# A change to a kernel

A Trainium2 kernel in Tile for eight cores. Each change is traced through the code before it is run; then its result is given, and at the end why.

## The inputs

From the reference program:

~~~python
kernel_name = 'mk_cond_seq_d2_seqx_r8_b1f871'
~~~

The reference program's inputs, by name, type and shape, before any split over the cores:

~~~text
x: bfloat16 [2, 512, 128]
cond_1024: bfloat16 [2, 128]
L0_cond_norm1_w: bfloat16 [128]
L0_cond_film1_w: bfloat16 [128, 256]
L0_cond_film1_b: bfloat16 [256]
L0_cond_q_w: bfloat16 [128, 128]
L0_cond_q_b: bfloat16 [128]
L0_cond_k_w: bfloat16 [128, 128]
L0_cond_k_b: bfloat16 [128]
L0_cond_v_w: bfloat16 [128, 128]
L0_cond_v_b: bfloat16 [128]
L0_cond_proj_w: bfloat16 [128, 128]
L0_cond_proj_b: bfloat16 [128]
L0_cond_norm2_w: bfloat16 [128]
L0_cond_film2_w: bfloat16 [128, 256]
L0_cond_film2_b: bfloat16 [256]
L0_cond_mlp_w1: bfloat16 [128, 512]
L0_cond_mlp_b1: bfloat16 [512]
L0_cond_mlp_w2: bfloat16 [512, 128]
L0_cond_mlp_b2: bfloat16 [128]
L1_cond_W_ada: bfloat16 [128, 128]
L1_cond_b_ada: bfloat16 [128]
L1_cond_ln1_g: bfloat16 [128]
L1_cond_ln1_b: bfloat16 [128]
L1_cond_Wqkv: bfloat16 [3072, 128]
L1_cond_qn_g: bfloat16 [64]
L1_cond_qn_b: bfloat16 [64]
L1_cond_kn_g: bfloat16 [64]
L1_cond_kn_b: bfloat16 [64]
L1_cond_Wout: bfloat16 [128, 1024]
L1_cond_mlp_g: bfloat16 [128]
L1_cond_mlp_b: bfloat16 [128]
L1_cond_Wgate: bfloat16 [8, 128]
L1_cond_fc1s: bfloat16 [8, 512, 128]
L1_cond_b1s: bfloat16 [8, 512]
L1_cond_fc2s: bfloat16 [8, 128, 512]
L1_cond_b2s: bfloat16 [8, 128]
~~~

## The kernel

This version passes the check below. Lines that stand in the diff are not repeated here, as marked.

~~~python
from concourse import mybir
import concourse.bass as bass
from concourse.masks import make_identity
F32 = mybir.dt.float32
F16 = mybir.dt.float16
BF = mybir.dt.bfloat16
AF = mybir.ActivationFunctionType
ALU = mybir.AluOpType
AX = mybir.AxisListType
# ... lines 10 to 16 stand in the diff
        "cond_1024": ("core_a", None),
        "L1_cond_Wout": (None, ("core_b", "hbm")),
        "L1_cond_fc1s": (("core_a", "core_b", "hbm"), None, None),
        "L1_cond_fc2s": (("core_a", "core_b", "hbm"), None, None),
    }
def all_gather(tc, every, mine):
    with tc.collective(replica_groups=GROUPS, shared_outs=[every[:]], sems=1) as cc:
        (recv,) = cc.sems
        inc = cc.remote_dma_broadcast_einops(every[:], mine[:], remote_sem=recv, repeat="R p f -> S p R f")
        cc.wait_inc(recv, inc, acquire=[every[:]])
def all_to_all(tc, got, give):
    with tc.collective(replica_groups=GROUPS, shared_outs=[got[:]], sems=1) as cc:
        (recv,) = cc.sems
        inc = cc.remote_dma_broadcast_einops(got[:], give[:], remote_sem=recv, rearrange="R P S F -> S P R F")
        cc.wait_inc(recv, inc, acquire=[got[:]])
def kernel(tc, ins, outs):
    with tc.manual_schedule(engines={ENG.Activation, ENG.PE, ENG.DVE}):
        body(tc, ins, outs)
def body(tc, ins, outs):
    nc = tc.nc
    out = outs[0]
    I0 = lambda n: ins["L0_cond_" + n]
    I1 = lambda n: ins["L1_cond_" + n]
    V, S, T, G, SP = nc.vector, nc.scalar, nc.tensor, nc.gpsimd, nc.sync
    r1 = lambda ap, n=1: ap.rearrange("(a d) -> a d", a=n)
    with tc.sbuf_pool(name="sb", bufs=1) as sb, tc.psum_pool(name="pw", bufs=1) as pw:
        def tl(shape, dt, name):
            return sb.tile(shape, dt, name=name)
        def scratch(shape, dt=F32):
            return pw.tile(list(shape), dt, name="w", tag="w", bufs=1)
        S.preload_act_table_set(NLE)
        wz = tl([128, 512], BF, "wz")
        V.memset(wz[:], 0.0)
        def warm(n, cols=512):
            w = scratch([128, 512])
            for _ in range(n):
                T.matmul(w[:, 0:cols], lhsT=wz[:, 0:128], rhs=wz[:, 0:cols], start=True, stop=True)
        ld = lambda o, i: SP.dma_start(out=o, in_=i)
        lg = lambda o, i: G.dma_start(out=o, in_=i)
        xall = tl([128, 4, 128], BF, "xall")
        vA = tl([4, 128], BF, "vA")
        vB0 = tl([2, 128], BF, "vB0")
        vB = tl([7, 128], BF, "vB")
        vC = tl([8, 128], BF, "vC")
        f1w = tl([128, 256], BF, "f1w")
        f2w = tl([128, 256], BF, "f2w")
        qkvw = tl([128, 3, 128], BF, "qkvw")
        projw = tl([128, 128], BF, "projw")
        projb = tl([1, 128], BF, "projb")
        w1b = tl([128, 512], BF, "w1b")
        w2b = tl([128, 4, 128], BF, "w2b")
        mlpb2 = tl([1, 128], BF, "mlpb2")
        fc1 = tl([128, 4, 128], BF, "fc1")
        fc2 = tl([128, 512], BF, "fc2")
        wq3 = tl([128, 3, 2, 128], BF, "wq3")
# ... lines 72 to 79 stand in the diff
        lg(vA[3:4, :], ins["cond_1024"][:, :])
        lg(vA[0:1, :], r1(I0("norm1_w")))
        ld(f1w[:], I0("film1_w")[:, :])
        ld(vA[1:3, :], r1(I0("film1_b"), 2))
        ld(qkvw[:, 0, :], I0("q_w")[:, :])
        ld(qkvw[:, 1, :], I0("k_w")[:, :])
        lg(vB0[0:1, :], r1(I0("q_b")))
        lg(vB0[1:2, :], r1(I0("v_b")))
        ld(qkvw[:, 2, :], I0("v_w")[:, :])
        ld(projw[:], I0("proj_w")[:, :])
        lg(projb[:], r1(I0("proj_b")))
        ld(fc1[:], I1("fc1s")[0].rearrange("(c p) d -> p c d", p=128))
        ld(fc2[:], I1("fc2s")[0])
        ld(f2w[:], I0("film2_w")[:, :])
        ld(w1b[:], I0("mlp_w1")[:, :])
        lg(vB[0:1, :], r1(I0("norm2_w")))
        lg(vB[1:3, :], r1(I0("film2_b"), 2))
        lg(vB[3:7, :], r1(I0("mlp_b1"), 4))
        ld(w2b[:], I0("mlp_w2").rearrange("(c p) d -> p c d", p=128))
        lg(mlpb2[:], r1(I0("mlp_b2")))
        pid = SP.partition_id()
        grp = SP.snap(pid % 4)
# ... lines 102 to 107 stand in the diff
            ld(
                wq3[:, c, :, :],
                I1("Wqkv")[bass.ds(grp * 256 + c * 1024, 256), :].rearrange("(j p) d -> p j d", p=128),
            )
        lg(vC[0:1, :], r1(I1("b_ada")))
        lg(vC[1:2, :], r1(I1("ln1_g")))
        lg(vC[2:3, :], r1(I1("ln1_b")))
        ld(wout[:], I1("Wout")[:, :].rearrange("d (j p) -> d j p", j=2))
        ld(wada[:], I1("W_ada")[:, :])
        ld(wgate[:], I1("Wgate")[:, :])
        for i, n in enumerate(["qn_g", "qn_b", "kn_g"]):
            (lg if i == 0 else ld)(
                vC[3 + i : 4 + i, :].rearrange("a (r d) -> a r d", r=2),
                r1(I1(n)).unsqueeze(1).broadcast_to([1, 2, 64]),
# ... lines 122 to 129 stand in the diff
        V.memset(eps5[:], 1e-5)
        onesr = tl([1, 128], BF, "onesr")
        V.memset(onesr[:], 1.0)
        onesc = tl([128, 1], BF, "onesc")
        V.memset(onesc[:], 1.0)
        blk2 = tl([128, 2], F16, "blk2")
        V.memset(blk2[:], 0.0)
        V.memset(blk2[0:64, 0:1], 1.0)
        V.memset(blk2[64:128, 1:2], 1.0)
# ... lines 139 to 145 stand in the diff
        G.memset(give[:], 0.0)
        def rsqrt(dst, src, scale, eps):
            S.activation(dst, src, AF.Ln, scale=scale, bias=eps[0 : dst.shape[0], :])
            S.activation(dst, dst, AF.Exp, scale=-0.5)
        x1 = tl([128, 128], F32, "x1")
        mine = tl([128, 128], F16, "mine")
        every = tl([128, 8, 128], F16, "every")
        eT = tl([128, 1024], BF, "eT")
        eW = tl([128, 8, 1024], BF, "eW")
        wqk = tl([128, 4, 128], F16, "wqk")
        M1 = tl([128, 4, 136], F16, "M1")
        qg = tl([128, 2], F32, "qg")
        waT = tl([128, 136], F32, "waT")
        x1T = tl([128, 128], F32, "x1T")
        with tc.psum_pool(name="ps0", bufs=1) as ps0:
            def pt(shape=(128, 512), dt=F32):
                return ps0.tile(list(shape), dt, name="p", tag="p", bufs=7)
            warm(3)
            ss = tl([128, 5], F32, "ss")
            rs = tl([128, 5], F32, "rs")
            sqj = tl([128, 5, 128], F32, "sqj")
            xo = xall[:, bass.ds(vgrp, 1), :].rearrange("p a d -> p (a d)")
            V.scalar_tensor_tensor(sqj[:, 4, :], xo, 1.0, xo, op0=ALU.mult, op1=ALU.mult, accum_out=ss[:, 4:5])
            rsqrt(rs[:, 4:5], ss[:, 4:5], 1.0 / 128, eps6)
            xT = tl([128, 4, 128], F32, "xT")
            xtp = pt([128, 4, 128], BF)
            for b in range(4):
                T.transpose(xtp[:, b, :], xall[:, b, :], idb[:])
            for b in range(4):
                if b < 2:
                    S.activation(sqj[:, b, :], xall[:, b, :], AF.Square, accum_out=ss[:, b : b + 1])
                else:
                    V.scalar_tensor_tensor(
                        sqj[:, b, :], xall[:, b, :], 1.0, xall[:, b, :], op0=ALU.mult, op1=ALU.mult,
                        accum_out=ss[:, b : b + 1],
                    )
            rsqrt(rs[:, 0:4], ss[:, 0:4], 1.0 / 128, eps6)
            xn0 = tl([128, 128], F32, "xn0")
            V.tensor_scalar(xn0[:], xo, rs[:, 4:5], None, op0=ALU.mult)
            def columns(rows, n, name):
                p = pt([128, 16], BF)
                T.transpose(p[:, 0:n], rows[:], idb[0:n, 0:n])
                c = tl([128, n], F32, name)
                V.tensor_copy(c[:], p[:, 0:n])
                return c, p
            AB = tl([128, 4], F32, "AB")
            def film(j, w, nw, fb):
                fps = pt([128, 2])
                T.matmul(fps[:, 0:1], lhsT=w[:, 0:128], rhs=condb[:], start=True, stop=True)
                T.matmul(fps[:, 1:2], lhsT=w[:, 128:256], rhs=condb[:], start=True, stop=True)
                V.tensor_tensor(AB[:, 2 * j : 2 * j + 2], fps[:], fb, op=ALU.add)
                V.tensor_scalar(
                    AB[:, 2 * j : 2 * j + 1], AB[:, 2 * j : 2 * j + 1], 1.0, nw, op0=ALU.add, op1=ALU.mult
                )
            warm(4, 256)
            pA = pt([128, 16], BF)
            T.transpose(pA[:, 0:4], vA[:], idb[0:4, 0:4])
            condb = tl([128, 1], BF, "condb")
            V.tensor_copy(condb[:], pA[:, 3:4])
            cA = tl([128, 4], F32, "cA")
            V.tensor_copy(cA[:], pA[:, 0:4])
            hop = pt([128, 128])
            T.transpose(hop[:], xn0[:], idf[:])
            wps = pt([128, 2, 128], BF)
            for i in range(2):
                T.transpose(wps[:, i, :], qkvw[:, i, :], idb[:])
            wT = tl([128, 2, 128], BF, "wT")
            V.tensor_copy(wT[:], wps[:])
            film(0, f1w, cA[:, 0:1], cA[:, 1:3])
            hTo = tl([128, 128], F32, "hTo")
            V.tensor_scalar(hTo[:], hop[:], AB[:, 0:1], AB[:, 1:2], op0=ALU.mult, op1=ALU.add)
            gps = pt([128, 128])
            T.matmul(gps[:], lhsT=wT[:, 0, :], rhs=wT[:, 1, :], start=True, stop=True)
            Gw = tl([128, 128], F32, "Gw")
            S.copy(Gw[:], gps[:])
            V.tensor_copy(xT[:], xtp[:])
            rrp = pt([128, 4, 128])
            for b in range(4):
                T.transpose(rrp[:, b, :], rs[:, b : b + 1].broadcast_to([128, 128]), idf[:])
            rrow = tl([128, 512], F32, "rrow")
            S.copy(rrow[:], rrp[:].rearrange("p a d -> p (a d)"))
            warm(2, 256)
            pB0 = pt([128, 16], BF)
            T.transpose(pB0[:, 0:2], vB0[:], idb[0:2, 0:2])
            vcb = tl([128, 2], BF, "vcb")
            V.tensor_copy(vcb[:], pB0[:, 0:2])
            qps = pt([128, 128])
            T.matmul(qps[:], lhsT=Gw[:], rhs=hTo[:], start=True, stop=True)
            bqp = pt([128, 1])
            T.matmul(bqp[:], lhsT=wT[:, 1, :], rhs=vcb[:, 0:1], start=True, stop=True)
            bq = tl([128, 1], F32, "bq")
            V.tensor_copy(bq[:], bqp[:])
            qT = tl([128, 128], F32, "qT")
            V.tensor_scalar(qT[:], qps[:], bq[:], AB[:, 0:1], op0=ALU.add, op1=ALU.mult)
            wps2 = pt([128, 128], BF)
            T.transpose(wps2[:], qkvw[:, 2, :], idb[:])
            wvT = tl([128, 128], BF, "wvT")
            V.tensor_copy(wvT[:], wps2[:])
            warm(1, 256)
            sps = pt([128, 512])
            T.matmul(sps[:], lhsT=qT[:], rhs=xT[:].rearrange("p a d -> p (a d)"), start=True, stop=True)
            mps0 = pt([128, 128])
            T.matmul(mps0[:], lhsT=wvT[:], rhs=projw[:], start=True, stop=True)
            vbb = tl([128, 128], BF, "vbb")
            V.tensor_copy(vbb[:], vcb[:, 1:2].broadcast_to([128, 128]))
            Bb = tl([128, 128], F32, "Bb")
            V.tensor_copy(Bb[:], AB[:, 1:2].broadcast_to([128, 128]))
            AM = tl([128, 2, 128], F32, "AM")
            S.activation(AM[:, 0, :], mps0[:], AF.Copy, scale=AB[:, 0:1])
            S.copy(AM[:, 1, :], mps0[:])
            up0 = pt([128, 4, 128])
            for b in range(4):
                T.matmul(up0[:, b, :], lhsT=xT[:, b, :], rhs=AM[:, 0, :], start=True, stop=True)
            cps = pt([128, 128])
            T.matmul(cps[:], lhsT=vbb[:], rhs=projw[:], start=True, stop=False)
            T.matmul(cps[:], lhsT=onesr[:], rhs=projb[:], start=False, stop=False)
            T.matmul(cps[:], lhsT=Bb[:], rhs=AM[:, 1, :], start=False, stop=True)
            sc0 = 128.0 ** -0.5
            ssb = tl([128, 512], F32, "ssb")
            mx = tl([128, 1], F32, "mx")
            V.tensor_tensor_reduce(
                out=ssb[:], in0=sps[:], in1=rrow[:], op0=ALU.mult, op1=ALU.max, scale=1.0, scalar=-3.0e38,
                accum_out=mx[:],
            )
            V.tensor_scalar(mx[:], mx[:], -sc0, None, op0=ALU.mult)
            p0 = tl([128, 4, 128], F32, "p0")
            den0 = tl([128, 1], F32, "den0")
            S.activation(p0[:].rearrange("p a d -> p (a d)"), ssb[:], AF.Exp, scale=sc0, bias=mx[:], accum_out=den0[:])
            U = tl([128, 4, 128], F32, "U")
            V.tensor_copy(U[:], up0[:])
# ... lines 276 to 284 stand in the diff
                    src = fc1[:, c, :] if half == 0 else fc2[:, c * 128 : (c + 1) * 128]
                    T.transpose(ep[:, c, :], src, idb[:])
                V.tensor_copy(eT[:, 512 * half : 512 * half + 512], ep[:].rearrange("p a d -> p (a d)"))
            all_gather(tc, eW, eT)
            pps = [pt([128, 2, 128]), pt([128, 2, 128])]
            pT = tl([128, 4, 128], F32, "pT")
            for b in range(4):
                T.transpose(pps[b % 2][:, b // 2, :], p0[:, b, :], idf[:])
            for b in range(4):
                if b % 2 == 0:
                    V.tensor_scalar(pT[:, b, :], pps[0][:, b // 2, :], rs[:, b : b + 1], None, op0=ALU.mult)
                else:
                    S.activation(pT[:, b, :], pps[1][:, b // 2, :], AF.Copy, scale=rs[:, b : b + 1])
            rd0 = tl([128, 1], F32, "rd0")
            V.reciprocal(rd0[:], den0[:])
            ops = pt([128, 128])
            for b in range(4):
                T.matmul(ops[:], lhsT=pT[:, b, :], rhs=U[:, b, :], start=(b == 0), stop=(b == 3))
            x1a = tl([128, 128], F32, "x1a")
            V.scalar_tensor_tensor(x1a[:], ops[:], rd0[:], xc[:], op0=ALU.mult, op1=ALU.add)
            ss2 = tl([128, 1], F32, "ss2")
            V.scalar_tensor_tensor(sqj[:, 0, :], x1a[:], 1.0, x1a[:], op0=ALU.mult, op1=ALU.mult, accum_out=ss2[:])
            w1f = tl([128, 512], F32, "w1f")
            V.tensor_copy(w1f[:], w1b[:])
            w2f = tl([128, 4, 128], F32, "w2f")
            G.tensor_copy(w2f[:], w2b[:])
            rsqrt(ss2[:], ss2[:], 1.0 / 128, eps6)
            S.preload_act_table(AF.Gelu)
            cB, _ = columns(vB, 7, "cB")
# ... lines 314 to 325 stand in the diff
                T.matmul(
                    upA[c % 2][:, c // 2, :], lhsT=w1f[:, c * 128 : (c + 1) * 128], rhs=h2T[:], start=True, stop=True
                )
# ... lines 329 to 367 stand in the diff
                T.matmul(xp[:], lhsT=uT[:, c, :], rhs=w2f[:, c, :], start=False, stop=(c == 3))
            V.tensor_tensor(x1[:], x1a[:], xp[:], op=ALU.add)
            st1 = tl([128, 6], F32, "st1")
            mv1 = tl([128, 2], F32, "mv1")
            V.bn_stats(st1[:], x1[:])
            V.bn_aggr(mv1[:], st1[:])
            rsqrt(mv1[:, 1:2], mv1[:, 1:2], 1.0, eps5)
            def layer_norm(xn, x, nm):
                st = tl([128, 6], F32, "st" + nm)
                mv = tl([128, 2], F32, "mv" + nm)
                V.bn_stats(st[:], x)
# ... lines 379 to 390 stand in the diff
                wsum[:].unsqueeze(2).broadcast_to([128, 8, 64]),
                op=ALU.subtract,
            )
            mps = [pt([128, 2, 136]), pt([128, 2, 136])]
            for h in range(4):
                j, o = h // 2, 64 * (h % 2)
                T.matmul(
                    mps[h % 2][:, j, :], lhsT=wq3[o : o + 64, 2, j, :], rhs=woT[o : o + 64, j, :], start=True, stop=True
                )
            M1v = M1[:].rearrange("p (j o) d -> p j o d", o=2)
            V.tensor_copy(M1v[:, :, 0, :], mps[0][:])
            S.copy(M1v[:, :, 1, :], mps[1][:])
            V.tensor_scalar(qg[:], cC[:, 3:5], cC[:, 5:6], 0.125, op0=ALU.mult, op1=ALU.mult)
# ... lines 404 to 410 stand in the diff
            def two():
                return ps1.tile([128, 2, 512], F32, name="s", tag="s", bufs=2)
            def one(shape, dt=F32):
# ... lines 414 to 420 stand in the diff
                T.matmul(qk[:, 0, :], lhsT=wqk[:, j, :], rhs=hBf, start=True, stop=True)
                T.matmul(qk[:, 1, :], lhsT=wqk[:, 2 + j, :], rhs=hBf, start=True, stop=True)
# ... lines 423 to 466 stand in the diff
                for o in range(2):
                    T.matmul(
                        sp_[:, o, :],
                        lhsT=kn[64 * o : 64 * o + 64, j, b * 128 : (b + 1) * 128],
                        rhs=qn[64 * o : 64 * o + 64, j, :],
# ... lines 472 to 484 stand in the diff
            tmpA = tl([128, 4, 136], F32, "tmpA")
            accs = {}
            def acc_at(j, o, nb):
                a = accs[j]
                return a[o][:, nb, :] if nb < 3 else a[2][:, o, :]
            def values(j, b):
                if b == 0:
                    accs[j] = [one([128, 3, 137]), one([128, 3, 137]), one([128, 2, 137])]
                for o in range(2):
                    for nb in range(4):
                        T.matmul(
                            acc_at(j, o, nb),
                            lhsT=pes[j, b][:, o, nb * 128 : (nb + 1) * 128],
                            rhs=vp[:, b, 2 * j + o, 0:137],
                            start=(b == 0 and (nb == 0 or (nb == 3 and o == 0))),
                            stop=(b == 3 and (nb == 2 or (nb == 3 and o == 1))),
                        )
                if b == 3:
                    finish(j)
            def finish(j):
                rd = tl([128, 2, 4], F32, f"rd{j}")
                a = accs[j]
                V.reciprocal(rd[:, 0, 0:3], a[0][:, :, 136])
                V.reciprocal(rd[:, 1, 0:3], a[1][:, :, 136])
                V.reciprocal(rd[:, :, 3], a[2][:, :, 136])
                if j == 0:
                    for nb in range(4):
                        V.tensor_scalar(part[:, nb, :], acc_at(0, 0, nb)[:, 0:136], rd[:, 0, nb : nb + 1], None, op0=ALU.mult)
                    for nb in range(4):
                        V.scalar_tensor_tensor(
                            part[:, nb, :], acc_at(0, 1, nb)[:, 0:136], rd[:, 1, nb : nb + 1], part[:, nb, :],
                            op0=ALU.mult, op1=ALU.add,
                        )
                else:
                    for nb in range(4):
                        S.activation(tmpA[:, nb, :], acc_at(1, 0, nb)[:, 0:136], AF.Copy, scale=rd[:, 0, nb : nb + 1])
                    for nb in range(4):
                        V.scalar_tensor_tensor(
                            part[:, nb, :], acc_at(1, 1, nb)[:, 0:136], rd[:, 1, nb : nb + 1], part[:, nb, :],
# ... lines 524 to 557 stand in the diff
            scores(1, 1)
            values(0, 3)
            scores(1, 2)
            values(1, 0)
            scores(1, 3)
            values(1, 1)
            values(1, 2)
            values(1, 3)
            warm(16, 256)
        got = tl([128, 8, 136], F16, "got")
        all_to_all(tc, got, give)
        with tc.psum_pool(name="ps2", bufs=1) as ps2:
            def two():
                return ps2.tile([128, 8, 128], F32, name="s2", tag="s2", bufs=2)
            def one(shape, dt=F32):
                return ps2.tile(list(shape), dt, name="a2", tag="a2", bufs=3)
            tkp = one([128, 128])
# ... lines 575 to 644 stand in the diff
                S.activation(hd[:], fp[:], AF.Gelu_apprx_tanh)
                hds[e] = hd
            ysb = tl([128, 8, 128], BF, "ysb")
            def down(e):
                for c in range(4):
                    T.matmul(
                        yp[:, e, :], lhsT=hds[e][:, c, :], rhs=eW[:, e, 512 + c * 128 : 512 + (c + 1) * 128],
                        start=False, stop=(c == 3 and e % 4 == 3),
                    )
            cnt = scratch([128, 8])
# ... lines 655 to 683 stand in the diff
            all_gather(tc, fall, fin)
            SP.dma_start(
                out=out.rearrange("a (p b) d -> p a b d", b=4), in_=fall[:].rearrange("p (a b) d -> p a b d", a=2)
            )
~~~

## The check

Each version is built for the chip and then run in the instruction-level simulator with its race detector on. The run must end, and the outputs must be finite and agree with the reference within bounds. A version can fail by a data race, a semaphore race, a deadlock, NaN or inf, wrong values, a read of memory that it has not written, or a refusal by the build. The simulator fills memory that was never written with NaN and refuses most reads of bytes that still belong to an earlier tile. Tile gives a tile its slot at its first write; tiles of one tag take their slots in the order in which the code first writes them, while other ready work may be reordered; a deadlock over slots is found when the kernel is built.

## Change 1, to the kernel above

~~~diff
--- before.py
+++ after.py
@@ -10,7 +10,8 @@
 ENG = mybir.EngineType
 GROUPS = [list(range(8))]
 NLE = "natural_log_exp_and_others"
-POOL_R = (6, 7)
+POOL_R = (7,)
+ACT_R = (6,)
 def input_shard_spec():
     return {
         "x": ("core_a", None, None),
@@ -72,8 +73,8 @@
         wout = tl([128, 2, 128], BF, "wout")
         wada = tl([128, 128], BF, "wada")
         wgate = tl([8, 128], BF, "wgate")
-        b1t = tl([4, 8, 128], BF, "b1t")
-        b2row = tl([1, 1024], BF, "b2row")
+        b1t = tl([128, 8, 128], BF, "b1t")
+        b2row = tl([128, 1024], BF, "b2row")
         idf = tl([128, 128], F32, "idf")
         make_identity(nc, idf[:])
         ld(xall[:], ins["x"][0].rearrange("(p b) d -> p b d", b=4))
@@ -102,6 +103,8 @@
         pv = V.partition_id()
         vgrp = V.snap(pv % 4)
         vb4 = nc.s_assert_within(V.snap((pv >> 2) * 4), 0, 4)
+        gv = G.partition_id()
+        gb4 = nc.s_assert_within(G.snap((gv >> 2) * 4), 0, 4)
         pp = T.partition_id()
         pb4 = nc.s_assert_within(T.snap((pp >> 2) * 4), 0, 4)
         for c in range(3):
@@ -122,8 +125,10 @@
             )
         ld(vC[6:7, :], r1(I1("mlp_g")))
         ld(vC[7:8, :], r1(I1("mlp_b")))
-        ld(b1t[:], I1("b1s").rearrange("e (c p) -> c e p", c=4))
-        ld(b2row[:], I1("b2s").rearrange("(a e) d -> a (e d)", a=1))
+        G.memset(b1t[:], 0.0)
+        G.memset(b2row[:], 0.0)
+        ld(b1t[0:4], I1("b1s").rearrange("e (c p) -> c e p", c=4))
+        ld(b2row[0:1, :], I1("b2s").rearrange("(a e) d -> a (e d)", a=1))
         eps6 = tl([128, 1], F32, "eps6")
         V.memset(eps6[:], 1e-6)
         eps5 = tl([128, 1], F32, "eps5")
@@ -139,7 +144,13 @@
         idb = tl([128, 128], BF, "idb")
         V.tensor_copy(idb[:], idf[:])
         idh = tl([128, 128], F16, "idh")
-        ind4 = tl([4, 4, 128], BF, "ind4")
+        ind4 = tl([128, 4, 128], BF, "ind4")
+        V.memset(ind4[:], 0.0)
+        row0 = tl([128, 128], BF, "row0")
+        V.memset(row0[:], 0.0)
+        V.memset(row0[0:1, :], 1.0)
+        onesc2 = tl([128, 1], BF, "onesc2")
+        V.memset(onesc2[:], 0.5)
         vp = tl([128, 4, 4, 138], F16, "vp")
         G.memset(vp[:, :, :, 136:138], 1.0)
         give = tl([128, 8, 136], F16, "give")
@@ -276,9 +287,12 @@
             xc = tl([128, 128], F32, "xc")
             V.tensor_tensor(xc[:], xo, cps[:], op=ALU.add)
             V.tensor_copy(idh[:], idf[:])
-            V.tensor_copy(ind4[:], idb[0:4, 0:4].unsqueeze(2).broadcast_to([4, 4, 128]))
+            V.tensor_copy(ind4[0:4], idb[0:4, 0:4].unsqueeze(2).broadcast_to([4, 4, 128]))
             sil = tl([128, 1], F32, "sil")
             S.activation(sil[:], cA[:, 3:4], AF.Exp, scale=-1.0)
+            V.tensor_scalar(sil[:], sil[:], 1.0, None, op0=ALU.add)
+            V.reciprocal(sil[:], sil[:])
+            V.tensor_tensor(sil[:], sil[:], cA[:, 3:4], op=ALU.mult)
             for half in range(2):
                 ep = pt([128, 4, 128], BF)
                 for c in range(4):
@@ -314,12 +328,33 @@
             film(1, f2w, cB[:, 0:1], cB[:, 1:3])
             xn2 = tl([128, 128], F32, "xn2")
             V.tensor_scalar(xn2[:], x1a[:], ss2[:], None, op0=ALU.mult)
-            warm(6, 256)
+            wqp = pt([128, 4, 128], BF)
+            for c in range(2):
+                for j in range(2):
+                    T.transpose(wqp[:, 2 * c + j, :], wq3[:, c, j, :], idb[:])
+            misc = pt([128, 544], BF)
+            T.transpose(misc[:, 0:128], wada[:], idb[:])
+            T.transpose(misc[:, 128:136], wgate[:], idb[0:8, 0:8])
+            for j in range(2):
+                T.transpose(misc[:, 256 + 128 * j : 384 + 128 * j], wout[:, j, :], idb[:])
+            T.transpose(misc[:, 512:520], vC[:], idb[0:8, 0:8])
+            warm(4, 256)
             h2p = pt([128, 128])
             T.transpose(h2p[:], xn2[:], idf[:])
             h2T = tl([128, 128], F32, "h2T")
             V.tensor_scalar(h2T[:], h2p[:], AB[:, 2:3], AB[:, 3:4], op0=ALU.mult, op1=ALU.add)
-            warm(1, 256)
+            wqf = tl([128, 8, 64], F32, "wqf")
+            V.tensor_copy(wqf[:], wqp[:].rearrange("p a (h d) -> p (a h) d", d=64))
+            V.tensor_copy(waT[:], misc[:, 0:136])
+            cC = tl([128, 8], F32, "cC")
+            V.tensor_copy(cC[:], misc[:, 512:520])
+            woT = tl([128, 2, 136], F16, "woT")
+            V.tensor_copy(woT[:, :, 0:128], misc[:, 256:512].rearrange("p (j d) -> p j d", j=2))
+            wgb = tl([128, 8], BF, "wgb")
+            V.tensor_copy(wgb[:], misc[:, 128:136])
+            wsum = tl([128, 8], F32, "wsum")
+            V.reduce_sum(wsum[:], wqf[:], axis=AX.X)
+            warm(3, 256)
             upA = [pt([128, 2, 128]), pt([128, 2, 128])]
             uT = tl([128, 4, 128], F32, "uT")
             for c in range(4):
@@ -329,39 +364,10 @@
             for c in range(4):
                 S.activation(uT[:, c, :], upA[c % 2][:, c // 2, :], AF.Gelu, bias=cB[:, 3 + c : 4 + c])
             S.preload_act_table_set(NLE)
-            wqp = pt([128, 4, 128], BF)
-            for c in range(2):
-                for j in range(2):
-                    T.transpose(wqp[:, 2 * c + j, :], wq3[:, c, j, :], idb[:])
-            wqf = tl([128, 8, 64], F32, "wqf")
-            V.tensor_copy(wqf[:], wqp[:].rearrange("p a (h d) -> p (a h) d", d=64))
-            wsum = tl([128, 8], F32, "wsum")
-            V.reduce_sum(wsum[:], wqf[:], axis=AX.X)
-            V.tensor_scalar(wsum[:], wsum[:], 1.0 / 64, None, op0=ALU.mult)
-            cC, _ = columns(vC, 8, "cC")
-            wap = pt([128, 2, 128], BF)
-            T.transpose(wap[:, 0, :], wada[:], idb[:])
-            T.transpose(wap[:, 1, 0:8], wgate[:], idb[0:8, 0:8])
-            V.tensor_copy(waT[:, 0:128], wap[:, 0, :])
-            V.tensor_copy(waT[:, 128:136], wap[:, 1, 0:8])
-            V.tensor_scalar(sil[:], sil[:], 1.0, None, op0=ALU.add)
-            V.reciprocal(sil[:], sil[:])
-            V.tensor_tensor(sil[:], sil[:], cA[:, 3:4], op=ALU.mult)
-            shp = pt([128, 1])
-            T.matmul(shp[:], lhsT=waT[:, 0:128], rhs=sil[:], start=True, stop=True)
-            lnb = tl([128, 1], F32, "lnb")
-            V.scalar_tensor_tensor(lnb[:], shp[:], cC[:, 0:1], cC[:, 2:3], op0=ALU.add, op1=ALU.add)
-            wop = pt([128, 2, 128], BF)
+            shp = pt([128, 24])
+            T.matmul(shp[:, 0:1], lhsT=waT[:, 0:128], rhs=sil[:], start=True, stop=True)
             for j in range(2):
-                T.transpose(wop[:, j, :], wout[:, j, :], idb[:])
-            wgb = tl([128, 8], BF, "wgb")
-            V.tensor_copy(wgb[:], wap[:, 1, 0:8])
-            wgp = pt([128, 2, 8])
-            for j in range(2):
-                T.matmul(wgp[:, j, :], lhsT=wout[:, j, :], rhs=wgb[:], start=True, stop=True)
-            woT = tl([128, 2, 136], F16, "woT")
-            V.tensor_copy(woT[:, :, 0:128], wop[:])
-            V.tensor_copy(woT[:, :, 128:136], wgp[:])
+                T.matmul(shp[:, 8 + 8 * j : 16 + 8 * j], lhsT=wout[:, j, :], rhs=wgb[:], start=True, stop=True)
             xp = pt([128, 128])
             T.matmul(xp[:], lhsT=onesr[:], rhs=mlpb2[:], start=True, stop=False)
             for c in range(4):
@@ -379,12 +385,16 @@
                 V.bn_aggr(mv[:], st[:])
                 rsqrt(mv[:, 1:2], mv[:, 1:2], 1.0, eps5)
                 V.tensor_scalar(xn[:], x, mv[:, 0:1], mv[:, 1:2], op0=ALU.subtract, op1=ALU.mult)
+            lnb = tl([128, 1], F32, "lnb")
+            V.scalar_tensor_tensor(lnb[:], shp[:, 0:1], cC[:, 0:1], cC[:, 2:3], op0=ALU.add, op1=ALU.add)
             xn3 = tl([128, 128], F32, "xn3")
             V.tensor_scalar(xn3[:], x1[:], mv1[:, 0:1], mv1[:, 1:2], op0=ALU.subtract, op1=ALU.mult)
             h3p = pt([128, 128])
             T.transpose(h3p[:], xn3[:], idf[:])
             V.tensor_scalar(mine[:], h3p[:], cC[:, 1:2], lnb[:], op0=ALU.mult, op1=ALU.add)
             all_gather(tc, every, mine)
+            V.tensor_copy(woT[:, :, 128:136], shp[:, 8:24].rearrange("p (j d) -> p j d", j=2))
+            V.tensor_scalar(wsum[:], wsum[:], 1.0 / 64, None, op0=ALU.mult)
             V.tensor_tensor(
                 wqk[:].rearrange("p a (h d) -> p (a h) d", d=64),
                 wqf[:],
@@ -404,7 +414,7 @@
             x1p = pt([128, 128])
             T.transpose(x1p[:], x1[:], idf[:])
             V.tensor_copy(x1T[:], x1p[:])
-            warm(14, 256)
+            warm(12, 256)
         qn = tl([128, 2, 512], F16, "qn")
         kn = tl([128, 2, 512], F16, "kn")
         with tc.psum_pool(name="ps1", bufs=1) as ps1:
@@ -414,7 +424,8 @@
                 return ps1.tile(list(shape), dt, name="a", tag="a", bufs=3)
             hBf = every[:, bass.ds(pb4, 4), :]
             var = scratch([128, 2, 2, 4, 2])
-            rv = tl([128, 2, 2, 4, 2], F32, "rv")
+            rv = tl([128, 2, 2, 4, 2], F16, "rv")
+            rl = tl([128, 2, 2, 4, 2], F32, "rl")
             qks, sqs = [], []
             for j in range(2):
                 qk = two()
@@ -423,44 +434,34 @@
                 qks.append(qk)
                 sqs.append(tl([128, 2, 512], F16, f"sq{j}"))
             raw = tl([128, 2, 2, 512], F16, "raw")
-            def square(j, i):
-                S.activation(sqs[j][:, i, :], qks[j][:, i, :], AF.Square)
-                V.tensor_copy(raw[:, j, i, :], qks[j][:, i, :])
+            raw = tl([128, 2, 2, 512], F16, "raw")
             def variance(j, i):
                 for b in range(4):
                     T.matmul(
                         var[:, j, i, b, :], lhsT=sqs[j][:, i, b * 128 : (b + 1) * 128], rhs=blk2[:],
                         start=True, stop=True,
                     )
-            def spread(j, i, b2):
-                for b in (2 * b2, 2 * b2 + 1):
+            def rsq(c):
+                S.activation(rl[c], var[c], AF.Ln, scale=1.0 / 64, bias=eps5[:])
+                S.activation(rv[c], rl[c], AF.Exp, scale=-0.5)
+            bcs = {}
+            def spread(j, i):
+                bcs[j, i] = one([128, 4, 128], F16)
+                for b in range(4):
                     for o in range(2):
                         T.transpose(
                             bcs[j, i][64 * o : 64 * o + 64, b, :],
                             rv[:, j, i, b, o : o + 1].broadcast_to([128, 64]),
-                            idf[:],
+                            idh[:],
                         )
-            def apply(j, i, b2):
-                c = slice(256 * b2, 256 * b2 + 256)
-                r = bcs[j, i][:, 2 * b2 : 2 * b2 + 2, :].rearrange("p b n -> p (b n)")
-                if i == 0:
-                    V.scalar_tensor_tensor(qn[:, j, c], raw[:, j, 0, c], qg[:, 0:1], r, op0=ALU.mult, op1=ALU.mult)
-                else:
-                    V.tensor_tensor(kn[:, j, c], raw[:, j, 1, c], r, op=ALU.mult)
-            bcs = {}
-            def spread_q(j):
-                bcs[j, 0] = one([128, 4, 128])
-                spread(j, 0, 0)
-                apply(j, 0, 0)
-                spread(j, 0, 1)
-                apply(j, 0, 1)
+            def apply_q(j):
+                r = bcs[j, 0][:].rearrange("p b n -> p (b n)")
+                V.scalar_tensor_tensor(qn[:, j, :], raw[:, j, 0, :], qg[:, 0:1], r, op0=ALU.mult, op1=ALU.mult)
+            def bias_q(j):
                 V.tensor_scalar(qn[:, j, :], qn[:, j, :], qg[:, 1:2], None, op0=ALU.add)
-            def spread_k(j):
-                bcs[j, 1] = one([128, 4, 128])
-                spread(j, 1, 0)
-                apply(j, 1, 0)
-                spread(j, 1, 1)
-                apply(j, 1, 1)
+            def apply_k(j, c):
+                r = bcs[j, 1][:].rearrange("p b n -> p (b n)")
+                V.tensor_tensor(kn[:, j, c], raw[:, j, 1, c], r[:, c], op=ALU.mult)
             pes = {}
             def scores(j, b):
                 sp_ = two()
@@ -472,13 +473,13 @@
                         start=True,
                         stop=True,
                     )
-                pe = sb.tile([128, 2, 512], BF, name="pe", tag="pe", bufs=5)
+                pe = sb.tile([128, 2, 512], BF, name="pe", tag="pe", bufs=6)
                 S.activation(pe[:], sp_[:], AF.Exp)
                 pes[j, b] = pe
-            def vproj(b, cp):
+            def vproj(b, cp, alloc=None):
                 hb = every[:, bass.ds(pb4 + b, 1), :].rearrange("p a d -> p (a d)")
                 for i in range(2):
-                    vpp = one([128, 2, 136])
+                    vpp = (alloc or one)([128, 2, 136])
                     T.matmul(vpp[:], lhsT=hb, rhs=M1[:, 2 * i : 2 * i + 2, :], start=True, stop=True)
                     cp(vp[:, b, 2 * i : 2 * i + 2, 0:136], vpp[:])
             part = tl([128, 4, 136], F32, "part")
@@ -524,34 +525,46 @@
                             op0=ALU.mult, op1=ALU.add,
                         )
                     for k in range(2):
-                        V.tensor_tensor(
-                            give[:, bass.ds(vb4 + 2 * k, 2), :], part[:, 2 * k : 2 * k + 2, :],
+                        (G if k == 0 else V).tensor_tensor(
+                            give[:, bass.ds((gb4 if k == 0 else vb4) + 2 * k, 2), :], part[:, 2 * k : 2 * k + 2, :],
                             tmpA[:, 2 * k : 2 * k + 2, :], op=ALU.add,
                         )
-            square(0, 0)
+            LO, HI, ALL = slice(0, 128), slice(128, 512), slice(0, 512)
+            S.activation(sqs[0][:, 0, :], qks[0][:, 0, :], AF.Square)
+            V.tensor_copy(raw[:, 0, 0, :], qks[0][:, 0, :])
             variance(0, 0)
-            rsqrt(rv[:, 0, 0], var[:, 0, 0], 1.0 / 64, eps5)
-            square(0, 1)
+            rsq((slice(None), 0, 0))
+            S.activation(sqs[0][:, 1, :], qks[0][:, 1, :], AF.Square)
+            V.tensor_copy(raw[:, 0, 1, :], qks[0][:, 1, :])
+            spread(0, 0)
             variance(0, 1)
-            rsqrt(rv[:, 0, 1], var[:, 0, 1], 1.0 / 64, eps5)
-            spread_q(0)
-            square(1, 0)
-            square(1, 1)
-            spread_k(0)
-            vproj(0, S.copy)
+            rsq((slice(None), 0, 1))
+            V.tensor_copy(raw[:, 1, 0, :], qks[1][:, 0, :])
+            G.tensor_tensor(sqs[1][:, 0, :], raw[:, 1, 0, :], raw[:, 1, 0, :], op=ALU.mult)
+            S.copy(raw[:, 1, 1, :], qks[1][:, 1, :])
+            G.tensor_tensor(sqs[1][:, 1, :], raw[:, 1, 1, :], raw[:, 1, 1, :], op=ALU.mult)
+            spread(0, 1)
+            apply_q(0)
+            apply_k(0, LO)
+            bias_q(0)
             scores(0, 0)
+            apply_k(0, HI)
+            scores(0, 1)
+            vproj(0, V.tensor_copy)
+            vproj(1, V.tensor_copy)
             for i in range(2):
                 variance(1, i)
-            rsqrt(rv[:, 1], var[:, 1], 1.0 / 64, eps5)
-            spread_q(1)
-            spread_k(1)
-            scores(0, 1)
-            vproj(1, V.tensor_copy)
+            rsq((slice(None), 1))
+            spread(1, 0)
+            apply_q(1)
+            bias_q(1)
+            scores(0, 2)
             vproj(2, V.tensor_copy)
-            vproj(3, V.tensor_copy)
-            scores(0, 2)
+            spread(1, 1)
+            apply_k(1, ALL)
             values(0, 0)
             scores(0, 3)
+            vproj(3, V.tensor_copy, scratch)
             values(0, 1)
             scores(1, 0)
             values(0, 2)
@@ -575,70 +588,73 @@
             lp = scratch([128, 8])
             T.matmul(tkp[:], lhsT=x1T[:], rhs=idf[:], start=True, stop=False)
             T.matmul(lp[:], lhsT=x1T[:], rhs=waT[:, 128:136], start=True, stop=False)
+            yp = two()
+            for k in range(2):
+                T.matmul(
+                    yp[:, 4 * k : 4 * k + 4, :].rearrange("p a d -> p (a d)"),
+                    lhsT=row0[:],
+                    rhs=b2row[:, 512 * k : 512 * k + 512],
+                    start=True,
+                    stop=False,
+                )
+            fps = {}
+            def fill(e):
+                fps[e] = one([128, 4, 128])
+                T.matmul(
+                    fps[e][:].rearrange("p a d -> p (a d)"), lhsT=b1t[:, e, :],
+                    rhs=ind4[:].rearrange("p a d -> p (a d)"), start=True, stop=False,
+                )
+            fill(0)
+            fill(1)
             gr_ = lambda r, a, c: got[:, bass.ds(pb4 + r, 1), a:c].rearrange("p a d -> p (a d)")
             for r in range(4):
+                T.matmul(tkp[:], lhsT=idh[:], rhs=gr_(r, 0, 128), start=False, stop=(r == 3))
+            for r in range(4):
                 T.matmul(lp[:], lhsT=idh[:], rhs=gr_(r, 128, 136), start=False, stop=(r == 3))
-            for r in range(4):
-                T.matmul(tkp[:], lhsT=idh[:], rhs=gr_(r, 0, 128), start=False, stop=(r == 3))
+            st2 = tl([128, 6], F32, "st2")
+            mv2 = tl([128, 2], F32, "mv2")
             lm = tl([128, 1], F32, "lm")
+            V.bn_stats(st2[:], tkp[:])
             V.reduce_max(lm[:], lp[:], axis=AX.X, negate=True)
+            V.bn_aggr(mv2[:], st2[:])
             ge = tl([128, 8], F32, "ge")
             gs = tl([128, 1], F32, "gs")
             S.activation(ge[:], lp[:], AF.Exp, bias=lm[:], accum_out=gs[:])
-            st2 = tl([128, 6], F32, "st2")
-            mv2 = tl([128, 2], F32, "mv2")
-            V.bn_stats(st2[:], tkp[:])
             V.reciprocal(gs[:], gs[:])
             gate = tl([128, 8], F32, "gate")
             V.tensor_scalar(gate[:], ge[:], gs[:], None, op0=ALU.mult)
             gall = tl([128, 8, 8], F32, "gall")
             all_gather(tc, gall, gate)
-            V.bn_aggr(mv2[:], st2[:])
             rsqrt(mv2[:, 1:2], mv2[:, 1:2], 1.0, eps5)
             S.preload_act_table(AF.Gelu_apprx_tanh)
             xn4 = tl([128, 128], F32, "xn4")
             V.tensor_scalar(xn4[:], tkp[:], mv2[:, 0:1], mv2[:, 1:2], op0=ALU.subtract, op1=ALU.mult)
             tok = tl([128, 128], F32, "tok")
-            V.tensor_copy(tok[:], tkp[:])
-            yp = two()
-            for k in range(2):
-                T.matmul(
-                    yp[:, 4 * k : 4 * k + 4, :].rearrange("p a d -> p (a d)"),
-                    lhsT=onesr[:],
-                    rhs=b2row[:, 512 * k : 512 * k + 512],
-                    start=True,
-                    stop=False,
-                )
             grow = two()
             gT = tl([128, 128], BF, "gT")
-            gp = one([128, 128])
+            gp = scratch([128, 128])
             def rows(es):
                 for e in es:
                     T.transpose(grow[:, e, :], gate[:, e : e + 1].broadcast_to([128, 128]), idf[:])
             rows(range(4))
             T.transpose(gp[:], xn4[:], idf[:])
             V.tensor_scalar(gT[:], gp[:], cC[:, 6:7], cC[:, 7:8], op0=ALU.mult, op1=ALU.add)
+            V.tensor_copy(tok[:], tkp[:])
             rows(range(4, 8))
             gsb = tl([128, 8, 128], F32, "gsb")
-            V.tensor_copy(gsb[:], grow[:])
-            cms = {}
+            S.copy(gsb[:], grow[:])
+            cms = {r: tl([128, 8, 128], BF, f"cm{r}") for r in range(8)}
             for r in range(8):
-                cm = tl([128, 8, 128], BF, f"cm{r}")
-                cms[r] = cm
                 if r in POOL_R:
                     for e in range(8):
-                        G.tensor_scalar(cm[:, e, :], gsb[:, e, :], gall[:, r, e : e + 1], None, op0=ALU.is_lt)
-                else:
+                        G.tensor_scalar(cms[r][:, e, :], gsb[:, e, :], gall[:, r, e : e + 1], None, op0=ALU.is_lt)
+                elif r not in ACT_R:
                     V.tensor_tensor(
-                        cm[:], grow[:], gall[:, r, :].unsqueeze(2).broadcast_to([128, 8, 128]), op=ALU.is_lt
+                        cms[r][:], grow[:], gall[:, r, :].unsqueeze(2).broadcast_to([128, 8, 128]), op=ALU.is_lt
                     )
             hds = {}
             def up(e):
-                fp = one([128, 4, 128])
-                T.matmul(
-                    fp[:].rearrange("p a d -> p (a d)"), lhsT=b1t[:, e, :], rhs=ind4[:].rearrange("p a d -> p (a d)"),
-                    start=True, stop=False,
-                )
+                fp = fps[e]
                 for c in range(4):
                     T.matmul(fp[:, c, :], lhsT=eW[:, e, c * 128 : (c + 1) * 128], rhs=gT[:], start=False, stop=(c == 3))
                 hd = sb.tile([128, 4, 128], BF, name="hd", tag="hd", bufs=3)
@@ -655,29 +671,41 @@
             def count(r):
                 for e in range(8):
                     T.matmul(
-                        cnt[:, e : e + 1], lhsT=cms[r][:, e, :], rhs=onesc[:], start=(r == 0 and e == 0),
-                        stop=(r == 7 and e == 7),
+                        cnt[:, e : e + 1], lhsT=cms[r][:, e, :], rhs=(onesc2 if r in ACT_R else onesc)[:],
+                        start=(r == order[0] and e == 0), stop=(r == order[-1] and e == 7),
                     )
+            order = [r for r in range(8) if r not in ACT_R + POOL_R] + list(POOL_R + ACT_R)
             up(0)
+            fill(2)
             up(1)
             for e in range(8):
+                if e + 3 < 8:
+                    fill(e + 3)
                 if e + 2 < 8:
                     up(e + 2)
+                if e >= 1:
+                    for r in ACT_R:
+                        S.activation(cms[r][:, e, :], grow[:, e, :], AF.Sign, scale=-1.0, bias=gall[:, r, e : e + 1])
                 down(e)
                 if e == 4:
                     S.copy(ysb[:, 0:4, :], yp[:, 0:4, :])
-                if e >= 2:
-                    count(e - 2)
+                if e >= 3:
+                    count(order[e - 3])
             S.copy(ysb[:, 4:8, :], yp[:, 4:8, :])
-            count(6)
-            count(7)
+            for r in ACT_R:
+                S.activation(cms[r][:, 0, :], grow[:, 0, :], AF.Sign, scale=-1.0, bias=gall[:, r, 0:1])
+            for r in order[5:]:
+                count(r)
             wm = tl([128, 8], F32, "wm")
-            V.scalar_tensor_tensor(wm[:], cnt[:], 127.5, gate[:], op0=ALU.is_lt, op1=ALU.mult)
+            V.scalar_tensor_tensor(wm[:], cnt[:], 127.75 - 64.0 * len(ACT_R), gate[:], op0=ALU.is_lt, op1=ALU.mult)
             fo = one([128, 128])
-            for e in range(8):
-                dg = sb.tile([128, 128], BF, name="dg", tag="dg", bufs=8)
-                V.tensor_scalar(dg[:], idb[:], wm[:, e : e + 1], None, op0=ALU.mult)
-                T.matmul(fo[:], lhsT=dg[:], rhs=ysb[:, e, :], start=(e == 0), stop=(e == 7))
+            dgs = [sb.tile([128, 128], BF, name="dg", tag="dg", bufs=8) for _ in range(8)]
+            for e in (5, 6, 7):
+                S.activation(dgs[e][:], idb[:], AF.Copy, scale=wm[:, e : e + 1])
+            for e in range(5):
+                V.tensor_scalar(dgs[e][:], idb[:], wm[:, e : e + 1], None, op0=ALU.mult)
+            for n, e in enumerate((0, 1, 5, 2, 6, 3, 4, 7)):
+                T.matmul(fo[:], lhsT=dgs[e][:], rhs=ysb[:, e, :], start=(n == 0), stop=(n == 7))
             fin = tl([128, 128], BF, "fin")
             V.tensor_tensor(fin[:], tok[:], fo[:], op=ALU.add)
             fall = tl([128, 8, 128], BF, "fall")
~~~

### Trace

1. Hunks in order.
 - `POOL_R` shrinks to (7,) and `ACT_R=(6,)` appears.
 - `b1t` and `b2row` become 128 partitions high; `gb4` is computed on GpSimd.
 - Zero memsets precede the loads into `b1t[0:4]` and `b2row[0:1]`.
 - `ind4` is heightened; `row0` and `onesc2` are new.
 - The `sil` arithmetic moves up.
 - The transposes `wqp`, `misc` move before `h2p` and their copies to after `h2T`; `shp` becomes [128,24].
 - `lnb`, the tail of `woT` and the `wsum` scaling move.
 - `rv` is F16, `rl` is new, `raw` is declared twice, `spread` uses F16; the order of the ps1 phase changes; `pe` goes to 6 buffers; `vproj(3)` uses tag `w`.
 - GpSimd writes half of `give`.
 - In ps2, `yp` and `fps` are preset early, `gp` goes to tag `w`, rank 6 is compared with Sign on ScalarE, counts are reordered, and `dgs` is split over two engines.

2. Padded biases. `fill` multiplies `lhsT=b1t[:, e, :]` by `ind4` over K=128. Could rows 4 to 127 be NaN? `G.memset(b1t[:], 0.0)` and `V.memset(ind4[:], 0.0)` cover both operands; the copies then overwrite rows 0 to 3. The memset and load overlap in one tile, so Tile orders them. `row0` is zero with row 0 one, and `b2row` rows 1 to 127 are zero, so `yp` begins as the same broadcast bias as before.

3. Moved weights. `misc` is 544 BF values, 1088 bytes, one bank. Ranges written are 0:136, 256:512 and 512:520. The reads are `misc[:, 0:136]`, `misc[:, 512:520]`, `misc[:, 256:512]` and `misc[:, 128:136]`; the gap 136:256 is never read. The Trainium skill's PSUM page says a two-byte transpose writes pairs of slots as words; every count here is even and every start is 4-byte aligned, so nothing spills. Nothing accumulates in that bank.

4. Names after the move. `waT`, `cC`, `wgb`, `wqf` and `wsum` are written before the `shp` matmuls and `lnb`. `sil` now follows its Exp directly on VectorE. `shp` writes columns 0, 8:16 and 16:24, each start=True, each complete alone; `lnb` reads column 0 and `woT[:, :, 128:136]` takes 8:24. That copy and the `wsum` scaling precede their readers, the `mps` matmuls and `wqk`.

5. Tag `p`, seven slots. The order is pps0, pps1, ops, the `cB` tile, fps, wqp, misc, then h2p. `h2p` needs one earlier release: pps, ops, cB and fps are all read by instructions written earlier. Then upA0, upA1, shp and xp follow; `wqp` and `misc` end before the Gelu reads. `shp` survives past `h3p`, but only with upA, xp and h3p beside it. No PE write waits on a later PE instruction.

6. `raw` is declared twice under one name with bufs=1. Would the second wait for the first for ever? The first handle is never written, because both `V.tensor_copy(raw[...` and `S.copy(raw[...` come after the rebinding. A slot is given at the first write, so the first tile takes none.

7. F16 spread. `rv`, `idh` and `bcs` are all F16, so input and output types of the transpose agree. `idh` is copied from `idf` in ps0. Output is 64 partitions at 0 or 64, with runs of 128 elements. `rl[c]` with `(slice(None), 0, 0)` is [128,4,2], equal to `var[c]`; `(slice(None), 1)` gives [128,2,4,2] on both. Both `apply` forms have one PSUM input, `r`. For j=1, GpSimd squares SBUF `raw` into SBUF `sqs`, with no PSUM operand.

8. Tag `s`, two slots: `qks` fill both. `scores(0,0)` needs qks[0], whose four readers are already written; `scores(0,1)` needs qks[1], read by the V copy and the S copy before. Keys: block 0 needs `LO`, written before `scores(0,0)`; `HI` precedes `scores(0,1)`. `bias_q(0)` precedes both.

9. Tag `a`, three slots: bcs00, bcs01, four vpp, bcs10, two vpp, bcs11, then three accumulators at `values(0,0)`. bcs11 is freed by `apply_k(1, ALL)` just before. While accs[0] holds all three slots, `vproj(3, V.tensor_copy, scratch)` takes tag `w`. Is `var` still there? Its last reader is the Ln in `rsq((slice(None), 1))`, earlier. `values(0,3)` comes after that vproj, and accs[1] after `finish(0)`. `values(0,0)` runs with three `pe` tiles written, so six slots suffice.

10. `give`: GpSimd writes `gb4` to `gb4+1` and VectorE `vb4+2` to `vb4+3`, with gb4 = vb4 in {0,4}. The rows are disjoint and at most 7, and `part` and `tmpA` are in SBUF. The zero memset is on the same tile, so Tile orders it.

11. ps2 slots. `a2` holds tkp, fps[0] and fps[1]. `fill(2)` needs tkp (ended by the `tok` copy) or fps[0] (ended by gelu 0); neither waits on `fill(2)`. At e=0 `fill(3)` needs fps[0]; at e=4 `fill(7)` needs fps[4], whose Gelu follows `up(4)` at e=2. `hd` for expert 3 needs `down(0)`, written before `up(3)`. The `w` slot goes lp, gp, cnt: the `ge` Exp ends lp and the `gT` operation ends gp. `yp` and `grow` fill `s2`.

12. Accumulation. `fill` sets the bank with start=True and `up` adds with start=False in the same four column blocks; tkp, lp and yp lie in separate banks, and cnt comes after lp and gp in the `w` slot. For cnt, `order` is [0,1,2,3,4,5,7,6]; the start is at rank 0, expert 0. Loop trips e=3 to 7 count ranks 0 to 4, and the tail counts 5, 7, 6. Every rank is counted once.

13. Sign. The value is sign(gall − grow), times 0.5, summed over 128 tokens: greater-count − 64 + half the ties. The threshold is 63.75. For a token without a tie, count 127 gives 63 and passes, 128 gives 64 and fails. On rank 6 the self tie adds 0.5: 63.5 passes, 64.5 fails. This matches the old `127.5`. All eight `cms[6]` slices are written: 1 to 7 in the loop and 0 after, before `count(6)`. ScalarE and VectorE both read `grow` banks; this is a collision hazard, and Tile serializes same-bank accesses of two engines.

14. Tail. The order (0,1,5,2,6,3,4,7) covers all eight experts, `dg` has eight slots, and `tok` is written before `fin`.

15. Weighing. No certain fault emerged. F16 `rv` adds rounding of about 5e-4, on a par with the F16 `qn` and `kn` it feeds, though top-k selection could flip at a near tie. The riskiest new access is Sign of `grow` beside the VectorE comparisons, closed by Tile's bank tracking; next is the unused `raw` handle, closed by slots being given at first write. A pass is the forecast.

Verdict before the run: it passes the check (chance of passing: 82 in 100).

### Result

The version passed the check.

## Why change 1 passed

A near version deadlocked:

~~~text
concourse.bass_interp.DeadlockException: Deadlock detected!
Tile a_674 (needed by I-675, InstMatmult from kernel.py::483) is waiting for a slot of tag 'a' (without tag= or offset=, a tile's tag is its name) of pool 'ps1' (bufs=3); all of that tag's slots are held by a_658, a_659, a_660.
If the tiles on a line above must be live at the same time, raise bufs= for their tag or give some of them another tag.
Core 0, ins I-676, InstTensorCopy from kernel.py::484 deadlocked waiting for instruction I-675, InstMatmult from kernel.py::483 to complete in instruction I-676
[cut]
~~~

From that version to this one:

~~~diff
--- before.py
+++ after.py
@@ -477,8 +477,8 @@
                 S.activation(pe[:], sp_[:], AF.Exp)
                 pes[j, b] = pe
-            def vproj(b, cp):
+            def vproj(b, cp, alloc=None):
                 hb = every[:, bass.ds(pb4 + b, 1), :].rearrange("p a d -> p (a d)")
                 for i in range(2):
-                    vpp = one([128, 2, 136])
+                    vpp = (alloc or one)([128, 2, 136])
                     T.matmul(vpp[:], lhsT=hb, rhs=M1[:, 2 * i : 2 * i + 2, :], start=True, stop=True)
                     cp(vp[:, b, 2 * i : 2 * i + 2, 0:136], vpp[:])
@@ -565,5 +565,5 @@
             values(0, 0)
             scores(0, 3)
-            vproj(3, V.tensor_copy)
+            vproj(3, V.tensor_copy, scratch)
             values(0, 1)
             scores(1, 0)
~~~

The tightest place is tag `a` of pool `ps1`, which has three slots. `values(0, 0)` runs `accs[j] = [one([128, 3, 137]), one([128, 3, 137]), one([128, 2, 137])]`, so all three are taken. They are last read in `finish(0)`, called only from `values(0, 3)`.

This change moves `vproj(3, ...)` from before `values(0, 0)` to after it and `scores(0, 3)`. Left on tag `a`, its first `vpp` would be a fourth tile, first written while the accumulators are live, and `values(0, 1)` to `values(0, 3)` come after it in the code. `values` itself reads `vp[:, b, ...]`, so `values(0, 3)` also needs what `vproj(3)` writes.

The near version shows this: `a_674`, needed by InstMatmult I-675, waits while `a_658, a_659, a_660` hold every slot. By the hunk header, line 483 is the matmul in `vproj`, so `a_674` is a `vpp` tile. The three holders are the accumulators: the numbers 661 to 673 fit the eight matmuls of `values(0, 0)` and the two tiles and three instructions of `scores(0, 3)`, which puts `a_674` first in `vproj(3)`. I-676, an InstTensorCopy, waits on I-675.

`vproj(3, V.tensor_copy, scratch)` with `(alloc or one)` puts both `vpp` tiles on tag `w`, which has one slot. Its holder `var` is last read by the Ln of `rsq((slice(None), 1))`, written earlier, and the second `vpp` follows the first one's copy.

In the original kernel `vproj(3, V.tensor_copy)` stood before `values(0, 0)`; that order protected it. The rule, that a tile waits until a slot of its tag is free, comes from the message.

On a chip. No chip run of this version is shown, and a pass in the simulator leaves that open.

The trace in hindsight. The forecast was right. Step 9 decided it: it listed the `a` tiles in order, saw that accs[0] "holds all three slots", and closed the moved `vproj(3, V.tensor_copy, scratch)` with tag `w` and the last read of `var`. The pass settles the doubts on the two tiles named `raw` in step 6, the slots of `ps2` in step 11 and the Sign threshold of step 13 as far as the check's inputs reach. Whether near-tied gates could flip under F16 `rv` on other inputs, as step 15 raised, is not run. No step rested on left-out lines. The naming in step 15 of Sign on `grow` as riskiest passed over the slot count that the near version broke.

To carry over. When a change moves a use of a shared PSUM tag past the first write of tiles that fill all its slots, check whether their last read comes only after that use and waits for it, as it does here through `values(0, 3)`; if so, keep the use before that first write, raise `bufs=` for the tag, or give the moved tile a tag whose holder has already been read.
